# A change to a kernel

A Trainium2 kernel in Tile for eight cores. Each change is traced through the code before it is run; then its result is given, and at the end why.

## The reference

~~~python
import numpy as np
import jax
import jax.numpy as jnp
def _softmax(x, axis=-1):
    return jax.nn.softmax(x, axis=axis)
def _gelu(x):
    return jax.nn.gelu(x, approximate=True)
def _silu(x):
    return jax.nn.silu(x)
def _sigmoid(x):
    return jax.nn.sigmoid(x)
def _layernorm(x, axis=-1, eps=1e-05):
    m = jnp.mean(x, axis=axis, keepdims=True)
    v = jnp.var(x, axis=axis, keepdims=True)
    return (x - m) / jnp.sqrt(v + eps)
def _scatter_add(tgt, idx, src, axis=0):
    return tgt.at[idx].add(src)
def _segment_sum(src, seg, n):
    return jax.ops.segment_sum(src, seg, n)
kernel_name = 'mk_flamingo_gated_d1_seqx_r8_20ba4e'
def setup_float32(seed: int=0):
    np.random.seed(seed)
    _w = jnp.asarray
    def _rec_inputs():
        import jax
        import jax.numpy as jnp
        _rk = jax.random.key(0)
        x = -0.0003929 + 0.9999 * jax.random.normal(jax.random.fold_in(_rk, 1), (1, 1024, 128), jnp.float32)
        _lenS = 1024 - jax.random.randint(jax.random.fold_in(_rk, 7), (1,), 0, max(1, 1024 // 4) + 1, jnp.int32)
        _lenS2 = 6404 - jax.random.randint(jax.random.fold_in(_rk, 8), (1,), 0, max(1, 6404 // 4) + 1, jnp.int32)
        _ctx_768P = jax.random.normal(jax.random.fold_in(_rk, 11), (1, 16, 96), jnp.float32)
        _ctx_768c = jax.random.dirichlet(jax.random.fold_in(_rk, 511), 0.3 * jnp.ones((16,), jnp.float32), (1, 6404))
        _ctx_768t = jnp.einsum('bsk,bkd->bsd', _ctx_768c, _ctx_768P)
        _ctx_768t = _ctx_768t * jax.lax.rsqrt(jnp.mean(jnp.square(_ctx_768t)) + 1e-12) * 0.953939
        ctx_768 = -7.36909e-05 + 0.999899 * (_ctx_768t + 0.3 * jax.random.normal(jax.random.fold_in(_rk, 611), (1, 6404, 96), jnp.float32))
        _g = jax.random.normal(jax.random.fold_in(_rk, 9001), (2, 1), jnp.float32)
        _g = jnp.sign(_g) * jnp.maximum(jnp.abs(_g), 1.0) + (_g == 0) * 1.0
        g_xattn = _g[0]
        g_ffn = _g[1]
        return (x, ctx_768, g_xattn, g_ffn)
    x, ctx_768, g_xattn, g_ffn = _rec_inputs()
    def _L0_xattn_setup():
        import jax, jax.numpy as jnp
        import numpy as np
        IMG_DIM, TXT_DIM, HID = (128, 96, 128)
        B, LQ, LK = (8, 256, 256)
        key = jax.random.key(0)
        ks = jax.random.split(key, 8)
        s_img = 1.0 / np.sqrt(IMG_DIM)
        s_txt = 1.0 / np.sqrt(TXT_DIM)
        return {'image_features': jax.random.normal(ks[0], (B, LQ, IMG_DIM), jnp.float32), 'text_features': jax.random.normal(ks[1], (B, LK, TXT_DIM), jnp.float32), 'Wq': jax.random.uniform(ks[2], (IMG_DIM, HID), jnp.float32, -s_img, s_img), 'bq': jax.random.uniform(ks[3], (HID,), jnp.float32, -s_img, s_img), 'Wk': jax.random.uniform(ks[4], (TXT_DIM, HID), jnp.float32, -s_txt, s_txt), 'bk': jax.random.uniform(ks[5], (HID,), jnp.float32, -s_txt, s_txt), 'Wv': jax.random.uniform(ks[6], (TXT_DIM, HID), jnp.float32, -s_txt, s_txt), 'bv': jax.random.uniform(ks[7], (HID,), jnp.float32, -s_txt, s_txt)}
    _L0_xattn_all = _L0_xattn_setup()
    _L0_xattn_in = {k: v for k, v in _L0_xattn_all.items() if k in ('Wq', 'bq', 'Wk', 'bk', 'Wv', 'bv')}
    del _L0_xattn_all
    def _L0_ffn_setup():
        import jax, jax.numpy as jnp
        import numpy as np
        B, S, D = (4, 256, 128)
        EXP = 4
        H = EXP * D
        E = 8
        TOP_K = 2
        key = jax.random.key(0)
        ks = jax.random.split(key, 8)
        scale1 = 1.0 / np.sqrt(D)
        scale2 = 1.0 / np.sqrt(H)
        x = jax.random.normal(ks[0], (B, S, D), dtype=jnp.float32)
        W1 = jax.random.uniform(ks[1], (E, D, H), jnp.float32, -scale1, scale1)
        b1 = jax.random.uniform(ks[2], (E, H), jnp.float32, -scale1, scale1)
        W2 = jax.random.uniform(ks[3], (E, H, D), jnp.float32, -scale2, scale2)
        b2 = jax.random.uniform(ks[4], (E, D), jnp.float32, -scale2, scale2)
        Wr = jax.random.uniform(ks[5], (D, E), jnp.float32, -scale1, scale1)
        br = jax.random.uniform(ks[6], (E,), jnp.float32, -scale1, scale1)
        return {'input_emb': x, 'W1': W1, 'b1': b1, 'W2': W2, 'b2': b2, 'Wr': Wr, 'br': br}
    _L0_ffn_all = _L0_ffn_setup()
    _L0_ffn_in = {k: v for k, v in _L0_ffn_all.items() if k in ('W1', 'b1', 'W2', 'b2', 'Wr', 'br')}
    del _L0_ffn_all
    return {'x': x, 'ctx_768': ctx_768, 'g_xattn': g_xattn, 'g_ffn': g_ffn, 'L0_xattn_Wq': _L0_xattn_in['Wq'], 'L0_xattn_bq': _L0_xattn_in['bq'], 'L0_xattn_Wk': _L0_xattn_in['Wk'], 'L0_xattn_bk': _L0_xattn_in['bk'], 'L0_xattn_Wv': _L0_xattn_in['Wv'], 'L0_xattn_bv': _L0_xattn_in['bv'], 'L0_ffn_W1': _L0_ffn_in['W1'], 'L0_ffn_b1': _L0_ffn_in['b1'], 'L0_ffn_W2': _L0_ffn_in['W2'], 'L0_ffn_b2': _L0_ffn_in['b2'], 'L0_ffn_Wr': _L0_ffn_in['Wr'], 'L0_ffn_br': _L0_ffn_in['br']}
def reference_float32(x, ctx_768, g_xattn, g_ffn, L0_xattn_Wq, L0_xattn_bq, L0_xattn_Wk, L0_xattn_bk, L0_xattn_Wv, L0_xattn_bv, L0_ffn_W1, L0_ffn_b1, L0_ffn_W2, L0_ffn_b2, L0_ffn_Wr, L0_ffn_br):
    import jax
    import jax.numpy as jnp
    def _L0_xattn_ref(image_features, text_features, Wq, bq, Wk, bk, Wv, bv):
        import jax, jax.numpy as jnp
        import numpy as np
        IMG_DIM, TXT_DIM, HID = (128, 96, 128)
        B, LQ, LK = (8, 256, 256)
        query = jnp.einsum('bqi,ih->bqh', image_features, Wq) + bq
        key = jnp.einsum('bkt,th->bkh', text_features, Wk) + bk
        value = jnp.einsum('bkt,th->bkh', text_features, Wv) + bv
        scale = 1.0 / jnp.sqrt(jnp.asarray(HID, query.dtype))
        scores = jnp.einsum('bqh,bkh->bqk', query, key) * scale
        weights = jax.nn.softmax(scores, axis=-1)
        attended = jnp.einsum('bqk,bkh->bqh', weights, value)
        return attended
    def _L0_ffn_ref(input_emb, W1, b1, W2, b2, Wr, br):
        import jax, jax.numpy as jnp
        import numpy as np
        B, S, D = (4, 256, 128)
        EXP = 4
        H = EXP * D
        E = 8
        TOP_K = 2
        logits = jnp.einsum('bsd,de->bse', input_emb, Wr) + br
        route_w = jax.nn.softmax(logits, axis=-1)
        _, topk_idx = jax.lax.top_k(route_w, TOP_K)
        mask = jax.nn.one_hot(topk_idx, E, dtype=route_w.dtype).sum(-2)
        routed = route_w * mask
        routed = routed / routed.sum(axis=-1, keepdims=True)
        h = jax.nn.relu(jnp.einsum('bsd,edh->ebsh', input_emb, W1) + b1[:, None, None, :])
        expert_out = jnp.einsum('ebsh,ehd->ebsd', h, W2) + b2[:, None, None, :]
        return jnp.einsum('bse,ebsd->bsd', routed, expert_out)
    x = x + jnp.tanh(g_xattn[0]) * _L0_xattn_ref(_layernorm(x, axis=-1), ctx_768, L0_xattn_Wq, L0_xattn_bq, L0_xattn_Wk, L0_xattn_bk, L0_xattn_Wv, L0_xattn_bv)
    x = x + jnp.tanh(g_ffn[0]) * _L0_ffn_ref(_layernorm(x, axis=-1), L0_ffn_W1, L0_ffn_b1, L0_ffn_W2, L0_ffn_b2, L0_ffn_Wr, L0_ffn_br)
    return x
_drawn_inputs = setup_float32
def setup_float32(seed=0):
    import zlib
    import numpy as np
    out = dict(_drawn_inputs(seed))
    spreads = {}
    factors = {'L0_xattn_bq': 8.0, 'L0_xattn_bk': 8.0, 'L0_ffn_b1': 4.13, 'L0_ffn_b2': 3.433}
    for name, (base, spread) in spreads.items():
        noise = np.random.default_rng([zlib.crc32(name.encode()), seed]).standard_normal(out[name].shape)
        drawn = base * np.exp(spread * noise) if base else spread * noise
        out[name] = jnp.asarray(drawn.astype(out[name].dtype))
    for name, factor in factors.items():
        out[name] = (out[name] * factor).astype(out[name].dtype)
    return out
def setup_inputs():
    return {k: jnp.asarray(v).astype(jnp.bfloat16) for k, v in setup_float32(0).items()}
def reference(**inputs):
    out = reference_float32(**{k: v.astype(jnp.float32) for k, v in inputs.items()})
    return jax.tree.map(lambda v: v.astype(jnp.bfloat16), out)
~~~

## The kernel

This version passes the check below.

~~~python
from concourse import mybir
from concourse.masks import make_identity
F32 = mybir.dt.float32
BF16 = mybir.dt.bfloat16
ACT = mybir.ActivationFunctionType
ALU = mybir.AluOpType
AX = mybir.AxisListType
ET = mybir.EngineType
def input_shard_spec():
    return {"x": (None, ("core_a", "core_b", "hbm"), None)}
def kernel(tc, ins, outs):
    nc = tc.nc
    x, ctx = ins["x"], ins["ctx_768"]
    out = outs[0]
    D, T, E, H = 128, 96, 8, 512
    sizes = [4, 8, 8, 8, 8, 8, 4, 3]
    G = len(sizes)
    first = [sum(sizes[:g]) for g in range(G)]
    scale = 128.0 ** -0.5
    act, dve, pe, pool, sp = nc.scalar, nc.vector, nc.tensor, nc.gpsimd, nc.sync
    with tc.sbuf_pool(name="sb", bufs=1) as sb, tc.psum_pool(name="P", bufs=1) as P:
        cnt = [0]
        def bank(b, shape, dt, n="t"):
            cnt[0] += 1
            nm = "%s_%d" % (n, cnt[0])
            return P.tile(shape, dt, offset=2048 * b, name=nm, tag=nm)
        def S(shape, dt, n):
            return sb.tile(shape, dt, name=n, tag=n)
        with tc.manual_schedule(engines={ET.PE, ET.Activation, ET.DVE, ET.Pool, ET.SP}):
            x_bf = S([128, D], BF16, "x_bf")
            wq = S([128, 128], BF16, "wq")
            wk = S([96, 128], BF16, "wk")
            bq = S([128, 1], BF16, "bq")
            wv = S([97, 129], BF16, "wv")
            gg = S([128, 2], BF16, "gg")
            w1 = S([128, E, H], BF16, "w1")
            w2 = S([128, E, 4 * 128], BF16, "w2")
            c_view = ctx[0, 0:6400, :].rearrange("(p n) d -> p (n d)", p=128)
            c_nat = []
            def load_ctx(g):
                n0, n1 = first[g], min(50, first[g] + sizes[g])
                t = S([128, (n1 - n0) * T], BF16, "c_nat%d" % g)
                sp.dma_start(out=t[:], in_=c_view[:, n0 * T:n1 * T])
                c_nat.append(t)
            act.preload_act_table_set("natural_log_exp_and_others")
            sp.dma_start(out=x_bf[:], in_=x[0])
            sp.dma_start(out=wq[:], in_=ins["L0_xattn_Wq"][:, :])
            sp.dma_start(out=wk[:], in_=ins["L0_xattn_Wk"][:, :])
            load_ctx(0)
            for g in range(1, G):
                load_ctx(g)
            sp.dma_start(out=wv[0:96, 0:128], in_=ins["L0_xattn_Wv"][:, :])
            sp.dma_start(out=wv[96:97, 0:128], in_=ins["L0_xattn_bv"].rearrange("(o d) -> o d", o=1))
            sp.dma_start(out=gg[:, 0:1], in_=ins["g_xattn"].rearrange("(o d) -> o d", o=1).to_broadcast((128, 1)))
            sp.dma_start(out=gg[:, 1:2], in_=ins["g_ffn"].rearrange("(o d) -> o d", o=1).to_broadcast((128, 1)))
            for h in range(2):
                e = slice(4 * h, 4 * h + 4)
                sp.dma_start(out=w1[:, e, :], in_=ins["L0_ffn_W1"][e].rearrange("e d h -> d e h"))
            for h in range(2):
                e = slice(4 * h, 4 * h + 4)
                sp.dma_start(out=w2[:, e, :], in_=ins["L0_ffn_W2"][e].rearrange("e (p c) d -> p e (c d)", c=4))
            warm = S([128, 512], BF16, "warm")
            dve.memset(warm[:], 0.0)
            pool.dma_start(out=bq[:], in_=ins["L0_xattn_bq"].rearrange("(p o) -> p o", o=1))
            id_b = S([128, 128], BF16, "id_b")
            make_identity(nc, id_b[:])
            c_aug = [S([128, n, T + 1], BF16, "c_aug%d" % g) for g, n in enumerate(sizes)]
            pool.memset(c_aug[G - 1][:, 2, :], 0.0)
            pool.memset(c_aug[G - 1][0:4, 2, T:T + 1], 1.0)
            pool.dma_start(out=c_aug[G - 1][0:4, 2, 0:T], in_=ctx[0, 6400:6404, :])
            wr = S([128, 8], BF16, "wr")
            pool.dma_start(out=wr[:], in_=ins["L0_ffn_Wr"][:, :])
            br = S([128, 8], BF16, "br")
            pool.dma_start(out=br[:], in_=ins["L0_ffn_br"].rearrange("(o d) -> o d", o=1).to_broadcast((128, 8)))
            b1 = S([128, H], BF16, "b1")
            dve.memset(b1[:], 0.0)
            pool.dma_start(out=b1[0:8, :], in_=ins["L0_ffn_b1"][:, :])
            b2 = S([128, 128], BF16, "b2")
            dve.memset(b2[:], 0.0)
            pool.dma_start(out=b2[0:8, :], in_=ins["L0_ffn_b2"][:, :])
            eps = S([128, 1], F32, "eps")
            dve.memset(eps[:], 1e-5)
            mean_w = S([128, 128], F32, "mean_w")
            dve.memset(mean_w[:], 1.0 / 128)
            dve.memset(wv[:, 128:129], 0.0)
            dve.memset(wv[96:97, 128:129], 1.0)
            for g in range(G):
                n = min(sizes[g], 50 - first[g])
                dve.memset(c_aug[g][:, 0:n, T:T + 1], 1.0)
            def warmup(b, k, n=512):
                t = bank(b, [128, 512], F32, "warm")
                for _ in range(k):
                    pe.matmul(t[:, 0:n], warm[:, 0:128], warm[:, 0:n], start=True, stop=True)
            def ln_stats(src, tag):
                st = S([128, 6], F32, "st" + tag)
                dve.bn_stats(st[:], src)
                mv = S([128, 2], F32, "mv" + tag)
                dve.bn_aggr(mv[:], st[:])
                rs = S([128, 1], F32, "rs" + tag)
                act.activation(rs[:], mv[:, 1:2], ACT.Ln, bias=eps[:])
                act.activation(rs[:], rs[:], ACT.Exp, scale=-0.5)
                return mv, rs
            ctxT = [S([96, n * 128], BF16, "ctxT%d" % g) for g, n in enumerate(sizes)]
            tp = {}
            def transp(g, part=slice(0, 8)):
                if g not in tp:
                    tp[g] = bank((0, 1, 7)[g % 3], [96, 8, 128], BF16, "pt")
                p = tp[g]
                for n in range(sizes[g])[part]:
                    src = c_aug[G - 1][:, 2, 0:T] if first[g] + n == 50 else c_nat[g][:, n * T:(n + 1) * T]
                    pe.transpose(p[:, n, :], src, id_b[:])
                return p[:, 0:sizes[g], :].rearrange("p n k -> p (n k)")
            mv1, rs1 = ln_stats(x_bf[:], "1")
            xn = S([128, D], BF16, "xn")
            dve.tensor_scalar(xn[:], x_bf[:], mv1[:, 0:1], rs1[:], op0=ALU.subtract, op1=ALU.mult)
            warmup(2, 5)
            pw = bank(4, [128, 128], BF16)
            pe.transpose(pw[:], wq[:], id_b[:])
            wqT = S([128, 128], BF16, "wqT")
            act.copy(wqT[:], pw[:])
            warmup(2, 1)
            pw2 = bank(5, [128, 96], BF16)
            pe.transpose(pw2[:], wk[:], id_b[0:96, 0:96])
            wkT = S([128, 96], BF16, "wkT")
            act.copy(wkT[:], pw2[:])
            t0 = transp(0)
            pa = bank(4, [128, 96], F32)
            pe.matmul(pa[:], wqT[:], wkT[:], start=True, stop=True)
            am = S([128, 96], BF16, "am")
            act.activation(am[:], pa[:], ACT.Copy, scale=scale)
            px = bank(6, [128, 128], BF16)
            pe.transpose(px[:], xn[:], id_b[:])
            xnT = S([128, 128], BF16, "xnT")
            dve.tensor_copy(xnT[:], px[:])
            pc = bank(5, [96, 1], F32)
            pe.matmul(pc[:], wkT[:], bq[:], start=True, stop=True)
            cb = S([96, 1], F32, "cb")
            act.activation(cb[:], pc[:], ACT.Copy, scale=scale)
            act.copy(ctxT[0][:], t0)
            t1 = transp(1, slice(0, 4))
            pq = bank(6, [96, 128], F32)
            pe.matmul(pq[:], am[:], xnT[:], start=True, stop=True)
            qp = S([96, 128], BF16, "qp")
            dve.tensor_scalar(qp[:], pq[:], cb[:], None, op0=ALU.add)
            transp(1, slice(4, 8))
            dve.tensor_copy(ctxT[1][:], t1)
            for g in range(G):
                n = min(sizes[g], 50 - first[g])
                pool.tensor_copy(c_aug[g][:, 0:n, 0:T], c_nat[g][:].rearrange("p (n d) -> p n d", d=T))
            o = bank(6, [97, 128], F32, "o")
            pts = [S([128, n, 128], BF16, "pts%d" % g) for g, n in enumerate(sizes)]
            def pv(g):
                for n in range(sizes[g]):
                    pe.matmul(o[:], c_aug[g][:, n, :], pts[g][:, n, :], start=(g == 0 and n == 0), stop=(g == G - 1 and n == sizes[g] - 1))
            th = S([128, 2], F32, "th")
            def scores(g):
                ps = bank(2 + 2 * (g % 2), [128, 8, 128], F32, "ps")
                for n in range(sizes[g]):
                    pe.matmul(ps[:, n, :], ctxT[g][:, n * 128:(n + 1) * 128], qp[:], start=True, stop=True)
                act.activation(pts[g][:], ps[:, 0:sizes[g], :], ACT.Exp)
            for g in range(G):
                if g < G - 1:
                    scores(g)
                if g + 2 < G:
                    t = transp(g + 2)
                    dve.tensor_copy(ctxT[g + 2][:], t)
                if g == G - 2:
                    scores(G - 1)
                if g:
                    pv(g - 1)
                if g == 3:
                    act.activation(th[:], gg[:], ACT.Exp, scale=2.0)
                    dve.tensor_scalar(th[:], th[:], 1.0, None, op0=ALU.add)
                    dve.reciprocal(th[:], th[:])
                    dve.tensor_scalar(th[:], th[:], -2.0, 1.0, op0=ALU.mult, op1=ALU.add)
                    dve.tensor_scalar(wv[:, 0:128], wv[:, 0:128], th[0:97, 0:1], None, op0=ALU.mult)
                    wr_f = S([128, 8], F32, "wr_f")
                    dve.tensor_copy(wr_f[:], wr[:])
                    br_f = S([128, 8], F32, "br_f")
                    dve.tensor_copy(br_f[:], br[:])
                    id_f = S([128, 128], F32, "id_f")
                    dve.tensor_copy(id_f[:], id_b[:])
                if g == 5:
                    pm = bank(7, [128, 8], F32)
                    pe.matmul(pm[:], mean_w[:], wr_f[:], start=True, stop=True)
                    wr_c = S([128, 8], F32, "wr_c")
                    dve.tensor_sub(wr_c[:], wr_f[:], pm[:])
            pv(G - 1)
            yb = [None] * 8
            hb = [None] * 8
            hbank = [2, 3, 4, 5, 0, 1, 2, 3]
            ybank = [7, 6]
            def prefill_y(e):
                yb[e] = bank(ybank[e % 2], [128, 128], F32, "y")
                pe.matmul(yb[e][:], id_b[:, e:e + 1].to_broadcast((128, 128)), b2[:], start=True, stop=False)
            def prefill_h(e):
                hb[e] = bank(hbank[e], [128, 4, 128], F32, "h")
                for c in range(4):
                    pe.matmul(hb[e][:, c, :], b1[:, c::4], id_b[:, e:e + 1].to_broadcast((128, 128)), start=(c == 0), stop=False)
            oT = S([97, 128], BF16, "oT")
            dve.tensor_copy(oT[:], o[:])
            prefill_h(4)
            prefill_h(5)
            pat = bank(7, [128, 129], F32)
            pe.matmul(pat[:], oT[:], wv[:], start=True, stop=True)
            rc = S([128, 1], F32, "rc")
            dve.reciprocal(rc[:], pat[:, 128:129])
            x2 = S([128, D], F32, "x2")
            dve.scalar_tensor_tensor(x2[:], pat[:, 0:128], rc[:], x_bf[:], op0=ALU.mult, op1=ALU.add)
            prefill_h(0)
            prefill_h(1)
            px2 = bank(6, [128, 128], F32)
            pe.transpose(px2[:], x2[:], id_f[:])
            x2T = S([128, 128], F32, "x2T")
            mv2, rs2 = ln_stats(x2[:], "2")
            act.copy(x2T[:], px2[:])
            xn2 = S([128, D], BF16, "xn2")
            dve.tensor_scalar(xn2[:], x2[:], mv2[:, 0:1], rs2[:], op0=ALU.subtract, op1=ALU.mult)
            prefill_h(2)
            prefill_h(3)
            plg = bank(6, [128, 8], F32)
            pe.matmul(plg[:], x2T[:], wr_c[:], start=True, stop=True)
            px3 = bank(7, [128, 128], BF16)
            pe.transpose(px3[:], xn2[:], id_b[:])
            xT = S([128, 128], BF16, "xT")
            dve.tensor_copy(xT[:], px3[:])
            lgs = S([128, 8], F32, "lgs")
            dve.scalar_tensor_tensor(lgs[:], plg[:], rs2[:], br_f[:], op0=ALU.mult, op1=ALU.add)
            top = S([128, 8], F32, "top")
            dve.max(top[:], lgs[:])
            lgm = S([128, 8], F32, "lgm")
            dve.tensor_scalar(lgm[:], lgs[:], top[:, 0:1], None, op0=ALU.subtract)
            hs = [S([128, 4, 128], BF16, "hs%d" % e) for e in range(E)]
            def l1(e):
                pre = True
                if e >= 6:
                    prefill_h(e)
                for c in range(4):
                    pe.matmul(hb[e][:, c, :], w1[:, e, c::4], xT[:], start=not pre, stop=(c == 3 or not pre))
            def relu(e, eng, c=slice(0, 4)):
                if eng is act:
                    act.activation(hs[e][:, c, :], hb[e][:, c, :], ACT.Relu)
                else:
                    dve.tensor_scalar(hs[e][:, c, :], hb[e][:, c, :], 0.0, None, op0=ALU.max)
            rt = S([128, 8], F32, "rt")
            sm = S([128, 1], F32, "sm")
            y = S([128, D], F32, "y")
            yo = S([128, D], BF16, "yo")
            def l2(e):
                prefill_y(e)
                for c in range(4):
                    pe.matmul(yb[e][:], hs[e][:, c, :], w2[:, e, c * 128:(c + 1) * 128], start=False, stop=(c == 3))
            def comb(e):
                dve.scalar_tensor_tensor(yo[:] if e == E - 1 else y[:], yb[e][:], rt[:, e:e + 1], x2[:] if e == 0 else y[:], op0=ALU.mult, op1=ALU.add)
            l1(0)
            relu(0, act)
            act.activation(lgm[:], lgm[:], ACT.Exp)
            l1(1)
            relu(1, dve)
            dve.scalar_tensor_tensor(rt[:], lgs[:], top[:, 1:2], lgm[:], op0=ALU.is_ge, op1=ALU.mult, accum_out=sm[:])
            dve.reciprocal(sm[:], sm[:])
            dve.tensor_scalar(rt[:], rt[:], sm[:], th[:, 1:2], op0=ALU.mult, op1=ALU.mult)
            l1(2)
            relu(2, act)
            l2(0)
            l1(3)
            relu(3, act)
            comb(0)
            for e in range(4, 8):
                l2(e - 3)
                l1(e)
                relu(e, act)
                comb(e - 3)
            for e in range(5, 8):
                l2(e)
                comb(e)
        every = sb.tile([128, 8, 128], BF16, name="every")
        with tc.collective(replica_groups=[list(range(8))], shared_outs=[every[:]], sems=1) as cc:
            (recv,) = cc.sems
            inc = cc.remote_dma_broadcast_einops(every[:], yo[:], remote_sem=recv, repeat="R p f -> S p R f")
            cc.wait_inc(recv, inc, acquire=[every[:]])
        sp.dma_start(out=out[0].rearrange("(r p) d -> p r d", p=128), in_=every[:])
~~~

## The check

Each version is built for the chip and then run in the instruction-level simulator with its race detector on. The run must end, and the outputs must be finite and agree with the reference within bounds. A version can fail by a data race, a semaphore race, a deadlock, NaN or inf, wrong values, a read of memory that it has not written, or a refusal by the build. The simulator fills memory that was never written with NaN and refuses most reads of bytes that still belong to an earlier tile. Tile gives a tile its slot at its first write; tiles of one tag take their slots in the order in which the code first writes them, while other ready work may be reordered; a deadlock over slots is found when the kernel is built.

## Change 1, to the kernel above

~~~diff
--- before.py
+++ after.py
@@ -31,10 +31,16 @@
             wq = S([128, 128], BF16, "wq")
             wk = S([96, 128], BF16, "wk")
             bq = S([128, 1], BF16, "bq")
-            wv = S([97, 129], BF16, "wv")
+            wv = S([98, 129], BF16, "wv")
             gg = S([128, 2], BF16, "gg")
             w1 = S([128, E, H], BF16, "w1")
             w2 = S([128, E, 4 * 128], BF16, "w2")
+            warm = S([128, 512], BF16, "warm")
+            dve.memset(warm[:], 0.0)
+            dve.memset(wv[:, 128:129], 0.0)
+            dve.memset(wv[96:98, 0:128], 0.0)
+            dve.memset(wv[96:98, 128:129], 1.0)
+            dve.memset(wv[96:97, 128:129], 0.0)
             c_view = ctx[0, 0:6400, :].rearrange("(p n) d -> p (n d)", p=128)
             c_nat = []
             def load_ctx(g):
@@ -59,14 +65,12 @@
             for h in range(2):
                 e = slice(4 * h, 4 * h + 4)
                 sp.dma_start(out=w2[:, e, :], in_=ins["L0_ffn_W2"][e].rearrange("e (p c) d -> p e (c d)", c=4))
-            warm = S([128, 512], BF16, "warm")
-            dve.memset(warm[:], 0.0)
             pool.dma_start(out=bq[:], in_=ins["L0_xattn_bq"].rearrange("(p o) -> p o", o=1))
             id_b = S([128, 128], BF16, "id_b")
             make_identity(nc, id_b[:])
-            c_aug = [S([128, n, T + 1], BF16, "c_aug%d" % g) for g, n in enumerate(sizes)]
+            c_aug = [S([128, n, T + 2], BF16, "c_aug%d" % g) for g, n in enumerate(sizes)]
             pool.memset(c_aug[G - 1][:, 2, :], 0.0)
-            pool.memset(c_aug[G - 1][0:4, 2, T:T + 1], 1.0)
+            pool.memset(c_aug[G - 1][0:4, 2, T:T + 2], 1.0)
             pool.dma_start(out=c_aug[G - 1][0:4, 2, 0:T], in_=ctx[0, 6400:6404, :])
             wr = S([128, 8], BF16, "wr")
             pool.dma_start(out=wr[:], in_=ins["L0_ffn_Wr"][:, :])
@@ -82,11 +86,11 @@
             dve.memset(eps[:], 1e-5)
             mean_w = S([128, 128], F32, "mean_w")
             dve.memset(mean_w[:], 1.0 / 128)
-            dve.memset(wv[:, 128:129], 0.0)
-            dve.memset(wv[96:97, 128:129], 1.0)
+            thv = S([98, 1], F32, "thv")
+            dve.memset(thv[:], 1.0)
             for g in range(G):
                 n = min(sizes[g], 50 - first[g])
-                dve.memset(c_aug[g][:, 0:n, T:T + 1], 1.0)
+                dve.memset(c_aug[g][:, 0:n, T:T + 2], 1.0)
             def warmup(b, k, n=512):
                 t = bank(b, [128, 512], F32, "warm")
                 for _ in range(k):
@@ -147,7 +151,7 @@
             for g in range(G):
                 n = min(sizes[g], 50 - first[g])
                 pool.tensor_copy(c_aug[g][:, 0:n, 0:T], c_nat[g][:].rearrange("p (n d) -> p n d", d=T))
-            o = bank(6, [97, 128], F32, "o")
+            o = bank(6, [98, 128], F32, "o")
             pts = [S([128, n, 128], BF16, "pts%d" % g) for g, n in enumerate(sizes)]
             def pv(g):
                 for n in range(sizes[g]):
@@ -173,7 +177,7 @@
                     dve.tensor_scalar(th[:], th[:], 1.0, None, op0=ALU.add)
                     dve.reciprocal(th[:], th[:])
                     dve.tensor_scalar(th[:], th[:], -2.0, 1.0, op0=ALU.mult, op1=ALU.add)
-                    dve.tensor_scalar(wv[:, 0:128], wv[:, 0:128], th[0:97, 0:1], None, op0=ALU.mult)
+                    dve.tensor_copy(thv[0:97], th[0:97, 0:1])
                     wr_f = S([128, 8], F32, "wr_f")
                     dve.tensor_copy(wr_f[:], wr[:])
                     br_f = S([128, 8], F32, "br_f")
@@ -197,8 +201,8 @@
                 hb[e] = bank(hbank[e], [128, 4, 128], F32, "h")
                 for c in range(4):
                     pe.matmul(hb[e][:, c, :], b1[:, c::4], id_b[:, e:e + 1].to_broadcast((128, 128)), start=(c == 0), stop=False)
-            oT = S([97, 128], BF16, "oT")
-            dve.tensor_copy(oT[:], o[:])
+            oT = S([98, 128], BF16, "oT")
+            dve.tensor_scalar(oT[:], o[:], thv[:], None, op0=ALU.mult)
             prefill_h(4)
             prefill_h(5)
             pat = bank(7, [128, 129], F32)
@@ -277,6 +281,6 @@
         every = sb.tile([128, 8, 128], BF16, name="every")
         with tc.collective(replica_groups=[list(range(8))], shared_outs=[every[:]], sems=1) as cc:
             (recv,) = cc.sems
-            inc = cc.remote_dma_broadcast_einops(every[:], yo[:], remote_sem=recv, repeat="R p f -> S p R f")
+            inc = cc.remote_dma_broadcast_einops(every[:], yo[:], remote_sem=recv, repeat="R (a b) f -> S (R a) b f", sizes={"a": 16})
             cc.wait_inc(recv, inc, acquire=[every[:]])
-        sp.dma_start(out=out[0].rearrange("(r p) d -> p r d", p=128), in_=every[:])
+        sp.dma_start(out=out[0].rearrange("(p b) d -> p b d", b=8), in_=every[:])
~~~

### Trace

1. The hunks, in order.
 - `wv` grows from [97,129] to [98,129]. `warm` and its memset move up, and the `wv` memsets move ahead of every DMA, now five DVE memsets in all.
 - `c_aug` blocks grow from T+1 = 97 to T+2 = 98 columns. The Pool memset of the tail block and the DVE ones loop cover columns 96 and 97.
 - A new tile `thv` [98,1] F32 is set to 1.0.
 - `o` in bank 6 becomes [98,128].
 - At g == 3 the scaling of `wv` by the gate is replaced with a copy of the gate into `thv[0:97]`.
 - `oT` becomes [98,128] and is made with a multiply by `thv`.
 - The broadcast pattern becomes `"R (a b) f -> S (R a) b f"` with a = 16, and the output view becomes `"(p b) d -> p b d"` with b = 8.

2. Contents of `wv`. Column 128 is first zeroed on all 98 rows. `wv[96:98, 0:128]` is then zeroed, and `wv[96:98, 128:129]` is set to 1.0. Last, `wv[96:97, 128:129]` goes back to 0.0. So column 128 holds 0 on rows 0 to 96 and 1 on row 97. Columns 0:128 hold Wv on rows 0 to 95 and bv on row 96, by two DMAs, and zeros on row 97. Each byte has a writer. The slices start at partition 0 or 96 and are bf16.

3. Could the zeroing of row 96 land after the bias DMA and wipe it? The memset `dve.memset(wv[96:98, 0:128], 0.0)` now stands before `sp.dma_start(out=wv[96:97, 0:128], ...)` in the code, and Tile tracks a write after a write and places the wait. SP waits for DVE memsets that have no input of their own, so no circle forms. The moved `warm` memset still precedes its first use in `warmup(2, 5)`.

4. The `c_aug` columns. For g = 0, n = min(4, 50) = 4; for g = 3, n = 8; for g = 7, first is 48 and n = min(3, 2) = 2. The ones loop writes columns 96:98 for those blocks, and Pool copies columns 0:96 from `c_nat`. Block 2 of group 7 is block 50: the whole 98 columns are zeroed, then rows 0:4 of columns 96:98 become 1.0, then the DMA fills rows 0:4 of columns 0:96. Padding rows 4 to 127 contribute zero to both sums. No element is left unwritten.

5. The PV accumulation. `pe.matmul(o[:], c_aug[g][:, n, :], pts[g][:, n, :], ...)` has lhsT [128,98], rhs [128,128] and output [98,128] F32, 512 bytes of bank 6. M = 98 covers four quadrants, as M = 97 did under the rounding to ⌈M/32⌉·32. Does another `first_mm` hit bank 6 while the sum is open? From g = 0 to `pv(G - 1)` the scores use banks 2 to 5 (a [128,8,128] F32 tile takes 4096 bytes, two banks), the transposes use 0, 1 and 7, and `pm` uses 7. Bank 6 is next used by `px2`, after the read of `o` into `oT`. The sum stays intact, with rows 96 and 97 both equal to the softmax denominator.

6. The gate. `thv` is 1.0 everywhere; at g == 3 `dve.tensor_copy(thv[0:97], th[0:97, 0:1])` writes tanh on rows 0 to 96 and leaves row 97 at 1.0. Source and destination are both [97,1] F32. The copy follows the four steps that turn exp(2g) into 1 − 2/(exp(2g)+1), all on DVE, and Tile places the needed waits.

7. `dve.tensor_scalar(oT[:], o[:], thv[:], None, op0=ALU.mult)` reads one PSUM tensor and a [98,1] F32 scalar in SBUF at the same start partition. One PSUM tensor input is legal for the Vector engine, and the output is bf16 in SBUF. `oT` rows 0 to 95 hold tanh times the unnormalised context sum, row 96 holds tanh times the denominator, and row 97 holds the bare denominator.

8. `pe.matmul(pat[:], oT[:], wv[:], ...)` contracts 98 rows. Columns 0:128 become tanh·(sum·Wv + denominator·bv), since row 97 of `wv` is zero there. Column 128 is row 97 times 1, the denominator. Had row 96 kept its 1, the denominator would be off by tanh; the last memset removes it. The reciprocal and the add of `x_bf` then give the reference. Rounding moves from the weight to `oT`, where one bf16 rounding already took place.

9. Space: `c_aug` grows by 51·2 = 102 bytes per partition, `wv` by none, and `thv` adds one small tile. `w1` and `w2` are 8 KiB each and `c_nat` and `c_aug` roughly 10 KiB each, far under the limit.

10. The exchange, by index. Sender R holds `yo[p, f]` with p = 8a + b, a in 0..15, b in 0..7. The new pattern puts it at `every[16R + a, b, f]`. For R = 0, p = 0 goes to [0,0]; for R = 3, p = 77 (a = 9, b = 5) goes to [57,5]; for R = 7, p = 127 goes to [127,7]. The store reads partition q, block b to row 8q + b: 0, 461 and 1023. The expected rows 128R + p are 0, 3·128+77 = 461 and 1023. The mapping is exact, and `every` keeps its shape [128,8,128]: 8·16 partitions, 8 blocks.

11. Do senders collide or leave holes? Sender R owns partitions 16R to 16R+15 and all eight blocks, 16·8·128 = 16384 elements, the size of `yo`. Eight senders fill the tile. The wait is `cc.wait_inc(recv, inc, acquire=[every[:]])`, with `inc` taken from the new call, so a changed number of transfers would reach the count through that value.

12. Is the source legal as a DMA operand? A plain view of `yo` as (a b) f steps partitions in its second dim, and the Trainium skill's DMA page warns that a non-leading SBUF dim stepping whole partitions mis-addresses. The pattern splits exactly that axis, so a single naive access pattern would be wrong. Whether the einops helper emits one such pattern or separates the transfers by partition is not printed. The call hands it the grouping and `sizes` expressly, so the lines do not establish a fault; the risk remains open.

13. The final store has `every` with partitions in dim 0 and 1024 contiguous elements after it, matching a contiguous 2 KiB run of DRAM per partition. Shapes are [128,8,128] on both sides, and it follows the acquire of `every`.

14. Weighing: the denominator split, the moved memsets and the row mapping all close by count. The riskiest access is the remote transfer that regroups partitions; its index result is closed by `rearrange("(p b) d -> p b d", b=8)`, while its lowering rests on the helper. The forecast is a pass, with mis-addressing or a refusal of that transfer as the main remaining danger.

Verdict before the run: it passes the check (chance of passing: 71 in 100).

### Result

The version passed the check.

## Why change 1 passed

A near version gave wrong values:

~~~text
AssertionError: relative error 6.001445e-02 > 2e-2
assert 0.06001445480796233 < 0.02
~~~

From that version to this one:

~~~diff
--- before.py
+++ after.py
@@ -36,4 +36,10 @@
             w1 = S([128, E, H], BF16, "w1")
             w2 = S([128, E, 4 * 128], BF16, "w2")
+            warm = S([128, 512], BF16, "warm")
+            dve.memset(warm[:], 0.0)
+            dve.memset(wv[:, 128:129], 0.0)
+            dve.memset(wv[96:98, 0:128], 0.0)
+            dve.memset(wv[96:98, 128:129], 1.0)
+            dve.memset(wv[96:97, 128:129], 0.0)
             c_view = ctx[0, 0:6400, :].rearrange("(p n) d -> p (n d)", p=128)
             c_nat = []
@@ -60,6 +66,4 @@
                 e = slice(4 * h, 4 * h + 4)
                 sp.dma_start(out=w2[:, e, :], in_=ins["L0_ffn_W2"][e].rearrange("e (p c) d -> p e (c d)", c=4))
-            warm = S([128, 512], BF16, "warm")
-            dve.memset(warm[:], 0.0)
             pool.dma_start(out=bq[:], in_=ins["L0_xattn_bq"].rearrange("(p o) -> p o", o=1))
             id_b = S([128, 128], BF16, "id_b")
@@ -83,8 +87,4 @@
             mean_w = S([128, 128], F32, "mean_w")
             dve.memset(mean_w[:], 1.0 / 128)
-            dve.memset(wv[:, 128:129], 0.0)
-            dve.memset(wv[96:98, 0:128], 0.0)
-            dve.memset(wv[96:98, 128:129], 1.0)
-            dve.memset(wv[96:97, 128:129], 0.0)
             thv = S([98, 1], F32, "thv")
             dve.memset(thv[:], 1.0)
~~~

The deciding place is row 96 of `wv`. The change zeroes `wv[96:98, 0:128]`, and the bias arrives there through `sp.dma_start(out=wv[96:97, 0:128], ...)`. The order of these two writes decides whether bv survives. In the passing version the memsets stand before the DMA in the code, and Tile orders overlapping writes as the code writes them, so the bias lands last.

In the near version `dve.memset(wv[96:98, 0:128], 0.0)` stands after that DMA. Properly ordered, it wipes bv: finite values, no race. The attention output then lacks the tanh-weighted bv, which the setup enlarges no further but whose size is up to about 0.1 per element. That fits "relative error 6.001445e-02 > 2e-2". The message names no buffer, so the link rests on the lines that differ; moving `warm` cannot change values.

The original kernel cleared only `wv[:, 128:129]` there, a column the DMAs do not write, so its late memsets were harmless.

The exchange stands on both sides of the near diff unseen, but the passing run's values agree: partition 16R + a, block b goes to row 8(16R + a) + b = 128R + p.

The trace in hindsight. Step 3 decided it: it asked whether the zeroing could land after the bias DMA and closed it by code order. Step 5's "Bank 6 is next used by `px2`, after the read of `o` into `oT`" holds, counted from `o` onward. Step 9 says "`c_nat` and `c_aug` roughly 10 KiB each"; recounted, 50·96·2 = 9600 and 51·98·2 = 9996 bytes, which agrees, and "51·2 = 102 bytes" holds too: 51 blocks times one added bf16 column is 102 bytes. Two counts are loose: the five memsets of step 1 include the one of `warm`, so four write `wv`, and the "four steps" of step 6 are four operations in three DVE instructions, after an Exp on ScalarE. Step 12 left the helper's lowering open; the pass shows that the simulator gets the right values, while no run on a chip is shown.

To carry over. When a memset is widened over bytes that a DMA also fills, check which of the two stands later in the code, because Tile keeps that order and the later write wins without any race.
